# Attention-times-values stage of the feed-forward block: key range split over all four PSUM quadrants, per-head-pair evacuation, and a folding matmul in place of the output transposes

A Trainium2 kernel in raw Bass, reviewed for correctness before it was run.

## The reference

~~~python
import numpy as np
import jax
import jax.numpy as jnp
def _softmax(x, axis=-1):
    return jax.nn.softmax(x, axis=axis)
def _gelu(x):
    return jax.nn.gelu(x, approximate=True)
def _silu(x):
    return jax.nn.silu(x)
def _sigmoid(x):
    return jax.nn.sigmoid(x)
def _layernorm(x, axis=-1, eps=1e-05):
    m = jnp.mean(x, axis=axis, keepdims=True)
    v = jnp.var(x, axis=axis, keepdims=True)
    return (x - m) / jnp.sqrt(v + eps)
def _scatter_add(tgt, idx, src, axis=0):
    return tgt.at[idx].add(src)
def _segment_sum(src, seg, n):
    return jax.ops.segment_sum(src, seg, n)
kernel_name = 'mk_prb_d1_jaxref_r2_1eebad'
def setup_inputs(seed: int=0):
    np.random.seed(seed)
    _w = jnp.asarray
    def _L0_attn_setup():
        import jax, jax.numpy as jnp
        import numpy as np
        N_HEADS = 16
        SEG = 64
        EPS = 1e-06
        def _sigma(x):
            return jax.nn.elu(x) + 1.0
        def _infini_attention(x, W_q, W_k, W_v, W_o, beta_param):
            B, T, D = x.shape
            H = N_HEADS
            dk = D // H
            assert T % SEG == 0
            S = T // SEG
            def proj(W):
                y = (x @ W.T).reshape(B, T, H, dk).transpose(0, 2, 1, 3)
                return y.reshape(B, H, S, SEG, dk).transpose(2, 0, 1, 3, 4)
            Qs, Ks, Vs = (proj(W_q), proj(W_k), proj(W_v))
            beta = jax.nn.sigmoid(beta_param).reshape(1, H, 1, 1)
            causal = jnp.triu(jnp.ones((SEG, SEG), dtype=bool), k=1)
            inv_sqrt_dk = 1.0 / jnp.sqrt(jnp.asarray(dk, x.dtype))
            M0 = jnp.zeros((B, H, dk, dk), dtype=x.dtype)
            z0 = jnp.zeros((B, H, dk), dtype=x.dtype)
            def step(carry, qkv):
                M, z = carry
                q, k, v = qkv
                sq = _sigma(q)
                denom_q = jnp.sum(sq * z[:, :, None, :], axis=-1, keepdims=True) + EPS
                A_mem = jnp.matmul(sq, M) / denom_q
                scores = jnp.matmul(q, jnp.swapaxes(k, -2, -1)) * inv_sqrt_dk
                scores = jnp.where(causal, -jnp.inf, scores)
                A_dot = jnp.matmul(jax.nn.softmax(scores, axis=-1), v)
                A_s = beta * A_mem + (1.0 - beta) * A_dot
                sk = _sigma(k)
                denom_k = jnp.sum(sk * z[:, :, None, :], axis=-1, keepdims=True) + EPS
                V_prev = jnp.matmul(sk, M) / denom_k
                M_new = M + jnp.einsum('bhtk,bhtv->bhkv', sk, v - V_prev)
                z_new = z + jnp.sum(sk, axis=-2)
                return ((M_new, z_new), A_s)
            (M, z), outs = jax.lax.scan(step, (M0, z0), (Qs, Ks, Vs))
            out = outs.transpose(1, 3, 0, 2, 4).reshape(B, S * SEG, H, dk)
            out = outs.transpose(1, 2, 0, 3, 4).reshape(B, H, T, dk)
            out = out.transpose(0, 2, 1, 3).reshape(B, T, D)
            out = out @ W_o.T
            return (out, M.mean(0), z.mean(0))
        def _reference_tuple_inner(x, W_q, W_k, W_v, W_o, beta_param):
            return _infini_attention(x, W_q, W_k, W_v, W_o, beta_param)
        key = jax.random.key(seed)
        kx, kq, kk, kv, ko = jax.random.split(key, 5)
        B, T, D = (4, 2048, 512)
        scale = D ** (-0.5)
        return {'x': jax.random.normal(kx, (B, T, D), dtype=jnp.float32), 'W_q': jax.random.normal(kq, (D, D), dtype=jnp.float32) * scale, 'W_k': jax.random.normal(kk, (D, D), dtype=jnp.float32) * scale, 'W_v': jax.random.normal(kv, (D, D), dtype=jnp.float32) * scale, 'W_o': jax.random.normal(ko, (D, D), dtype=jnp.float32) * scale, 'beta_param': jnp.zeros((N_HEADS,), dtype=jnp.float32)}
    _L0_attn_in = _L0_attn_setup()
    def _L0_ffn_setup():
        import jax, jax.numpy as jnp
        import numpy as np
        B, S, D, H, F = (4, 2048, 512, 16, 2048)
        CAP = 0.125
        ROPE_BASE = 10000.0
        def rmsnorm(x, g):
            return x * jax.lax.rsqrt(jnp.mean(x * x, -1, keepdims=True) + 1e-06) * g
        def rope(t, pos):
            hd = t.shape[-1]
            inv = 1.0 / ROPE_BASE ** (jnp.arange(0, hd, 2, dtype=jnp.float32) / hd)
            f = pos[:, None, :, None].astype(jnp.float32) * inv
            emb = jnp.concatenate([f, f], axis=-1)
            cos, sin = (jnp.cos(emb), jnp.sin(emb))
            rot = jnp.concatenate([-t[..., hd // 2:], t[..., :hd // 2]], axis=-1)
            return t * cos + rot * sin
        key = jax.random.key(seed)
        ks = jax.random.split(key, 9)
        scale = 0.02
        x = jax.random.normal(ks[0], (B, S, D), jnp.float32)
        causal = jnp.where(jnp.tril(jnp.ones((S, S), bool)), 0.0, -1000000000.0).astype(jnp.float32)
        attention_mask = jnp.broadcast_to(causal[None, None], (B, 1, S, S))
        position_ids = jnp.broadcast_to(jnp.arange(S, dtype=jnp.int32), (B, S))
        return {'x': x, 'attention_mask': attention_mask, 'position_ids': position_ids, 'router_w': jax.random.normal(ks[1], (D, 1), jnp.float32) * scale, 'router_b': jnp.zeros((1,), jnp.float32), 'wq': jax.random.normal(ks[2], (D, D), jnp.float32) * scale, 'wk': jax.random.normal(ks[3], (D, D), jnp.float32) * scale, 'wv': jax.random.normal(ks[4], (D, D), jnp.float32) * scale, 'wo': jax.random.normal(ks[5], (D, D), jnp.float32) * scale, 'w1': jax.random.normal(ks[6], (D, F), jnp.float32) * scale, 'w2': jax.random.normal(ks[7], (F, D), jnp.float32) * scale, 'ln1': jnp.ones((D,), jnp.float32), 'ln2': jnp.ones((D,), jnp.float32)}
    _L0_ffn_in = _L0_ffn_setup()
    _d = {'L0_attn_x': _L0_attn_in['x'], 'L0_attn_W_q': _L0_attn_in['W_q'], 'L0_attn_W_k': _L0_attn_in['W_k'], 'L0_attn_W_v': _L0_attn_in['W_v'], 'L0_attn_W_o': _L0_attn_in['W_o'], 'L0_attn_beta_param': _L0_attn_in['beta_param'], 'L0_ffn_attention_mask': _L0_ffn_in['attention_mask'], 'L0_ffn_position_ids': _L0_ffn_in['position_ids'], 'L0_ffn_router_w': _L0_ffn_in['router_w'], 'L0_ffn_router_b': _L0_ffn_in['router_b'], 'L0_ffn_wq': _L0_ffn_in['wq'], 'L0_ffn_wk': _L0_ffn_in['wk'], 'L0_ffn_wv': _L0_ffn_in['wv'], 'L0_ffn_wo': _L0_ffn_in['wo'], 'L0_ffn_w1': _L0_ffn_in['w1'], 'L0_ffn_w2': _L0_ffn_in['w2'], 'L0_ffn_ln1': _L0_ffn_in['ln1'], 'L0_ffn_ln2': _L0_ffn_in['ln2']}
    _x0 = _d['L0_attn_x']
    _d['L0_attn_x'] = jax.random.normal(jax.random.fold_in(jax.random.key(seed), 1), (1, 8192, 512), dtype=_x0.dtype)
    del _x0
    return _d
def reference(L0_attn_x, L0_attn_W_q, L0_attn_W_k, L0_attn_W_v, L0_attn_W_o, L0_attn_beta_param, L0_ffn_attention_mask, L0_ffn_position_ids, L0_ffn_router_w, L0_ffn_router_b, L0_ffn_wq, L0_ffn_wk, L0_ffn_wv, L0_ffn_wo, L0_ffn_w1, L0_ffn_w2, L0_ffn_ln1, L0_ffn_ln2):
    def _L0_attn_ref(x, W_q, W_k, W_v, W_o, beta_param):
        import jax, jax.numpy as jnp
        import numpy as np
        N_HEADS = 16
        SEG = 64
        EPS = 1e-06
        def _sigma(x):
            return jax.nn.elu(x) + 1.0
        def _infini_attention(x, W_q, W_k, W_v, W_o, beta_param):
            B, T, D = x.shape
            H = N_HEADS
            dk = D // H
            assert T % SEG == 0
            S = T // SEG
            def proj(W):
                y = (x @ W.T).reshape(B, T, H, dk).transpose(0, 2, 1, 3)
                return y.reshape(B, H, S, SEG, dk).transpose(2, 0, 1, 3, 4)
            Qs, Ks, Vs = (proj(W_q), proj(W_k), proj(W_v))
            beta = jax.nn.sigmoid(beta_param).reshape(1, H, 1, 1)
            causal = jnp.triu(jnp.ones((SEG, SEG), dtype=bool), k=1)
            inv_sqrt_dk = 1.0 / jnp.sqrt(jnp.asarray(dk, x.dtype))
            M0 = jnp.zeros((B, H, dk, dk), dtype=x.dtype)
            z0 = jnp.zeros((B, H, dk), dtype=x.dtype)
            def step(carry, qkv):
                M, z = carry
                q, k, v = qkv
                sq = _sigma(q)
                denom_q = jnp.sum(sq * z[:, :, None, :], axis=-1, keepdims=True) + EPS
                A_mem = jnp.matmul(sq, M) / denom_q
                scores = jnp.matmul(q, jnp.swapaxes(k, -2, -1)) * inv_sqrt_dk
                scores = jnp.where(causal, -jnp.inf, scores)
                A_dot = jnp.matmul(jax.nn.softmax(scores, axis=-1), v)
                A_s = beta * A_mem + (1.0 - beta) * A_dot
                sk = _sigma(k)
                denom_k = jnp.sum(sk * z[:, :, None, :], axis=-1, keepdims=True) + EPS
                V_prev = jnp.matmul(sk, M) / denom_k
                M_new = M + jnp.einsum('bhtk,bhtv->bhkv', sk, v - V_prev)
                z_new = z + jnp.sum(sk, axis=-2)
                return ((M_new, z_new), A_s)
            (M, z), outs = jax.lax.scan(step, (M0, z0), (Qs, Ks, Vs))
            out = outs.transpose(1, 3, 0, 2, 4).reshape(B, S * SEG, H, dk)
            out = outs.transpose(1, 2, 0, 3, 4).reshape(B, H, T, dk)
            out = out.transpose(0, 2, 1, 3).reshape(B, T, D)
            out = out @ W_o.T
            return (out, M.mean(0), z.mean(0))
        def _reference_tuple_inner(x, W_q, W_k, W_v, W_o, beta_param):
            return _infini_attention(x, W_q, W_k, W_v, W_o, beta_param)
        return _reference_tuple_inner(x, W_q, W_k, W_v, W_o, beta_param)[0]
    def _L0_ffn_ref(x, attention_mask, position_ids, router_w, router_b, wq, wk, wv, wo, w1, w2, ln1, ln2):
        import jax, jax.numpy as jnp
        import numpy as np
        B, S, D, H, F = (4, 2048, 512, 16, 2048)
        CAP = 0.125
        ROPE_BASE = 10000.0
        def rmsnorm(x, g):
            return x * jax.lax.rsqrt(jnp.mean(x * x, -1, keepdims=True) + 1e-06) * g
        def rope(t, pos):
            hd = t.shape[-1]
            inv = 1.0 / ROPE_BASE ** (jnp.arange(0, hd, 2, dtype=jnp.float32) / hd)
            f = pos[:, None, :, None].astype(jnp.float32) * inv
            emb = jnp.concatenate([f, f], axis=-1)
            cos, sin = (jnp.cos(emb), jnp.sin(emb))
            rot = jnp.concatenate([-t[..., hd // 2:], t[..., :hd // 2]], axis=-1)
            return t * cos + rot * sin
        b, s, d = x.shape
        hd = d // H
        weights = (x @ router_w)[..., 0] + router_b[0]
        k = int(CAP * s)
        topv, topi = jax.lax.top_k(weights, k)
        thr = topv[:, -1]
        sel_mask = (weights > thr[:, None]).astype(x.dtype)
        kc = k - 1
        sel_idx = jnp.sort(topi[:, :kc], axis=1)
        bidx = jnp.arange(b)[:, None]
        x_sel = x[bidx, sel_idx]
        pos_sel = position_ids[bidx, sel_idx]
        w_sel = weights[bidx, sel_idx]
        m = attention_mask[:, 0]
        m_sel = m[bidx[:, :, None], sel_idx[:, :, None], sel_idx[:, None, :]]
        hn = rmsnorm(x_sel, ln1)
        def heads(t):
            return t.reshape(b, kc, H, hd).transpose(0, 2, 1, 3)
        q = rope(heads(hn @ wq), pos_sel)
        kk = rope(heads(hn @ wk), pos_sel)
        v = heads(hn @ wv)
        sc = jnp.einsum('bhqd,bhkd->bhqk', q, kk) / np.sqrt(hd).astype(np.float32)
        sc = sc + m_sel[:, None]
        a = jax.nn.softmax(sc, axis=-1)
        o = jnp.einsum('bhqk,bhkd->bhqd', a, v).transpose(0, 2, 1, 3).reshape(b, kc, d) @ wo
        x1 = x_sel + o
        x2 = x1 + jax.nn.gelu(rmsnorm(x1, ln2) @ w1) @ w2
        proc = x2 * w_sel[..., None]
        out = jnp.zeros_like(x).at[bidx, sel_idx].set(proc)
        return out + x * (1.0 - sel_mask)[..., None]
    x = L0_attn_x
    xn = _layernorm(x, axis=-1)
    x = x + _L0_attn_ref(xn, L0_attn_W_q, L0_attn_W_k, L0_attn_W_v, L0_attn_W_o, L0_attn_beta_param) + _L0_ffn_ref(xn, L0_ffn_attention_mask, L0_ffn_position_ids, L0_ffn_router_w, L0_ffn_router_b, L0_ffn_wq, L0_ffn_wk, L0_ffn_wv, L0_ffn_wo, L0_ffn_w1, L0_ffn_w2, L0_ffn_ln1, L0_ffn_ln2)
    return x
_drawn_inputs = setup_inputs
def setup_inputs(seed=0):
    import zlib
    import numpy as np
    out = dict(_drawn_inputs(seed))
    spreads = {'L0_attn_beta_param': (0.0, 2.0), 'L0_ffn_ln1': (1.0, 0.6), 'L0_ffn_ln2': (1.0, 0.6)}
    factors = {'L0_ffn_wq': 8.0, 'L0_ffn_wk': 8.0, 'L0_ffn_wv': 4.283, 'L0_ffn_wo': 4.417}
    for name, (base, spread) in spreads.items():
        noise = np.random.default_rng([zlib.crc32(name.encode()), seed]).standard_normal(out[name].shape)
        drawn = base * np.exp(spread * noise) if base else spread * noise
        out[name] = jnp.asarray(drawn.astype(out[name].dtype))
    for name, factor in factors.items():
        out[name] = (out[name] * factor).astype(out[name].dtype)
    return out
~~~

## The kernel before

This version passed the check below.

Parts that the change does not touch are left out, as marked.

~~~python
from contextlib import ExitStack
import numpy as np
import concourse.bass as bass
from concourse import mybir
F32 = mybir.dt.float32
F32R = mybir.dt.float32r
BF16 = mybir.dt.bfloat16
I32 = mybir.dt.int32
U32 = mybir.dt.uint32
ALU = mybir.AluOpType
ACT = mybir.ActivationFunctionType
AX = mybir.AxisListType
def alone(eng, sem):
    eng.sem_inc(sem, 1)
P = 128
NEG = -1.0e30
MAGIC = 1597463007.0
def bc(t, n):
    return t.rearrange("p (m o) -> p m o", o=1).broadcast_to([t.shape[0], t.shape[1], n])
def bm(t, m):
    return t.rearrange("p (o n) -> p o n", o=1).broadcast_to([t.shape[0], m, t.shape[1]])
def infini_attention(nc, x, wqT, wkT, wvT, woT, beta, router_w, router_b, out, wcol):
    T, D = x.shape
    H = beta.shape[1]
    DK = D // H
    SEG = 64
    G = D // P
    J = P // DK
    TILES = 2
    SEGS = 4
    BT = TILES * P
    NB = T // BT
    VW = DK + 1
    SCALE = float(DK) ** -0.5
    with ExitStack() as ctx:
        def sb(name, shape, dt=F32):
            return ctx.enter_context(nc.sbuf_tensor(name, shape, dt))
        def sem(name):
            return ctx.enter_context(nc.semaphore(name))
# ... lines 40 to 65 left out
        QT = sb("QT", [P, 2, G, BT])
        KT = sb("KT", [P, 2, G, BT])
        SQT = sb("SQT", [P, 2, G, BT])
        SKT = sb("SKT", [P, G, BT])
        ET = sb("ET", [P, 2, 2, BT])
        RT = sb("RT", [P, 2, 2, BT])
        SK = sb("SK", [P, 2, TILES, D])
        DV = sb("DV", [P, 2, TILES, 2, H, VW])
        VS = sb("VS", [P, 2, TILES, H, VW])
        ksum = sb("ksum", [P, G, SEGS])
        Z = sb("Z", [P, 2, SEGS + 1, G])
        Zbd = sb("Zbd", [P, 2, G, 32])
        DT = sb("DT", [P, 512])
# ... lines 79 to 83 left out
        PT = sb("PT", [P, G, 2 * P])
# ... lines 85 to 89 left out
        AT = (sb("AT_high", [P, G, P], F32R), sb("AT_low", [P, G, P], F32R))
        outt = sb("outt", [P, 2, D])
        NA = sb("NA", [P, 2, G, DK])
        M = sb("M", [P, 2, G, DK])
        Mbd = sb("Mbd", [P, 2, G, P])
        proj = [ctx.enter_context(nc.psum_tensor(f"proj{i}", [P, 512], F32)) for i in range(2)]
        S = ctx.enter_context(nc.psum_tensor("S", [P, J, 512], F32))
        AB = ctx.enter_context(nc.psum_tensor("AB", [P, 2, G, 2, DK], F32))
        AM = ctx.enter_context(nc.psum_tensor("AM", [P, 512], F32))
# ... lines 99 to 138 left out
        ORDER = (["AST1", "OUT1", "KT0", "KT1", "V1", "SK1", "DEN", "DNT", "OUT0"],
                 ["QT0", "QT1", "AST0", "V0", "SK0", "XT0", "XT1"])
        FIRST = (["XF1", "QT1", "KT1", "V1", "SK1", "DEN", "DNT"],
# ... lines 142 to 176 left out
        PAIRS = NB // 2 - 1
# ... lines 178 to 181 left out
        def _(sp):
# ... lines 183 to 193 left out
            def store(h, n, a, name):
# ... lines 195 to 197 left out
                sp.sem_inc(s_of, 1)
            def half(m, p, first=False, ln=True, stage1=True):
                if ln:
                    sp.wait_ge(s_xu, m + 1)
# ... lines 202 to 288 left out
        def _(act):
# ... lines 290 to 324 left out
            def a_t(h, a):
                bank, _ = got(act, f"AST{a}", h)
                copy(AT[0][:, :, :], bank[:, :].rearrange("p (g t) -> p g t", g=G)).then_inc(s_ah, 1)
            def half(m, p, first=False, ln=True, stage1=True):
                pn = 1 - p
                prob(m, 0)
# ... lines 331 to 385 left out
        def _(dve):
# ... lines 387 to 460 left out
            def reciprocals(pn):
                N = 2 * TILES * H
# ... lines 463 to 486 left out
            def softmax_part(m, a):
                dve.wait_ge(s_pv, m * 2 + (a + 1))
                dve.wait_ge(s_as, m * 2 + a + 1)
                O = S[:, :, a * 256:a * 256 + G * VW].rearrange("p j (g d) -> p j g d", g=G)
# ... lines 491 to 505 left out
            def router(p, col):
# ... lines 507 to 509 left out
                link(dve.tensor_copy(col, wt[:, :]))
            def half(m, i, p, first=False, ln=True, stage1=True):
                pn = 1 - p
                n2 = (m + 1) * 2 if stage1 else None
# ... lines 514 to 612 left out
        def _(pe):
# ... lines 614 to 623 left out
            PARTS = ((0, 0), (0, 1), (1, 0))
            def feature(m, name, w, k, before=None, half=None):
                if before is not None:
                    for x in (0, 1):
# ... lines 628 to 729 left out
            def pv(m, mh, p, a, gs):
# ... lines 731 to 745 left out
                if gs[-1] == G - 1:
                    ins.then_inc(s_pv, 1)
            def as_transposes(h, n, a):
                pe.wait_ge(s_as, n + 2)
                bank, full = take(pe, f"AST{a}", h)
                for g in range(G):
                    ins = pe.transpose(bank[:, g * P:g * P + P], As[:, g * P:g * P + P], ident[:, :])
                ins.then_inc(full, 1)
            def out_proj(h, a):
# ... lines 755 to 760 left out
                ins.then_inc(full, 1)
            def half(m, mh, p, first=False, ln=True, stage1=True):
                pn = 1 - p
                n = m + 1 if stage1 else None
                n2 = (m + 1) * 2 if stage1 else None
                if stage1:
                    feature(m, "QT", wq, 0, ("XT", None if m == 0 else m - 1), half=0)
                if not first:
                    as_transposes(m, m * 2 - 1, 1)
# ... lines 770 to 843 left out
            scores(0, 0, 1)
            half(0, 0, 0, first=True)
            half(1, 0, 1)
            for i in range(1, PAIRS):
# ... lines 848 to 853 left out
def select_tokens(nc, w, thr, idx, K, weights, rows, l1, ident, inv, freq):
    NT = w.shape[1]
    N = P * NT
    Q = K // P
    BIG = 65536.0
    KNEG = float(N - K + 1)
    ROUND = 12582912.0
    STEPS = [(28, 7)] + [(s, 15) for s in range(24, -1, -4)]
    PART = 16
    PARTS = NT // PART
    with ExitStack() as ctx:
        def sb(name, shape, dt=F32):
            return ctx.enter_context(nc.sbuf_tensor(name, shape, dt))
        def sem(name):
            return ctx.enter_context(nc.semaphore(name))
        onesP = sb("onesP", [P, P])
        before = sb("before", [P, P])
        oneT = sb("oneT", [P, NT])
        laneu = sb("laneu", [P, P], U32)
# ... lines 873 to 906 left out
        pc = ctx.enter_context(nc.psum_tensor("pc", [P, 512], F32))
        pp = ctx.enter_context(nc.psum_tensor("pp", [P, 512], F32))
        pt = ctx.enter_context(nc.psum_tensor("pt", [P, 512], F32))
        pl = ctx.enter_context(nc.psum_tensor("pl", [P, 512], F32))
# ... lines 911 to 926 left out
        def _(pool):
# ... lines 928 to 932 left out
            for n, (s, _) in enumerate(STEPS):
                pool.memset(weight[:, n, :], float(2 ** s))
            pool.memset(before[:, :], 1.0).then_inc(s_k0, 1)
            pool.wait_ge(s_k0, 1)
            pool.affine_select(out=before[:, :], in_=before[:, :], compare_op=ALU.is_gt, fill=0.0,
                               base=0, pattern=[[1, P]], channel_multiplier=-1).then_inc(s_k, 1)
            pool.wait_ge(s_k, 1)
            for c in range(len(freq)):
                pool.memset(inv[:, c:c + 1], float(freq[c]))
            pool.memset(ident[:, :], 0.0).then_inc(s_diag, 1)
            pool.wait_ge(s_diag, 1)
            pool.affine_select(out=ident[:, :], in_=ident[:, :], compare_op=ALU.not_equal, fill=1.0,
                               base=0, pattern=[[-1, P]], channel_multiplier=1)
        @block.sync
# ... lines 947 to 953 left out
        def _(act):
            act.wait_ge(s_rows, 16 * len(rows))
            for n, (raw, high, _) in enumerate(weights):
                act.wait_ge(s_wd[n], 16)
                for c in range(raw.shape[1]):
                    act.activation(raw[:, c, :], raw[:, c, :], ACT.Copy, scale=l1[:, c:c + 1]).then_inc(s_scaled, 1)
                act.wait_ge(s_scaled, (n + 1) * raw.shape[1])
                act.activation(high[:, :, :], raw, ACT.Copy).then_inc(s_high, 1)
            act.wait_ge(s_high, len(weights))
        @block.tensor
        def _(pe):
            pe.wait_ge(s_k, 1)
            def total(n, c):
                pe.wait_ge(s_cnt, n + 1)
                pe.matmul(pc[:, 0:c], onesP[:, :], cnt[:, 0:c], start=True, stop=True).then_inc(s_tot, 1)
            total(0, 2)
            for n, (_, c) in enumerate(STEPS):
                total(n + 1, c)
            total(len(STEPS) + 1, 2)
            for n, x in enumerate((eq, chosen)):
                pe.wait_ge(s_x, n + 1)
                pe.matmul(pp[:, 0:NT], before[:, :], x[:, :], start=True, stop=True)
                pe.matmul(pt[:, 0:NT], onesP[:, :], x[:, :], start=True, stop=True).then_inc(s_pre, 1)
            for c in range(PARTS):
                pe.wait_ge(s_line, c + 1)
# ... lines 979 to 984 left out
        def _(dve):
# ... lines 986 to 1057 left out
            link(dve.tensor_copy(idx[:, :], entry[:, :]))
def rsqrt(dve, link, y, v, t, steps=4, guess=True):
    if guess:
        link(dve.tensor_scalar(y.bitcast(I32), v.bitcast(I32), -0.5, MAGIC, ALU.mult, ALU.add))
# ... lines 1062 to 1065 left out
def feed_forward(nc, x, maskT, positions, router_w, router_b, wq_d, wk_d, wv_d, wo_d, w1_d, w2_d, ln1, ln2,
                 w, thr, idx, out, cols_dram):
    D = x.shape[1]
    F = w1_d.shape[1]
    C = maskT.shape[0]
    H, DK = 16, 32
    Q = idx.shape[1]
    K = Q * P
    G = D // P
    J = P // DK
    CC = C // P
    FC = F // P
    HF = DK // 2
    INV = 1.0 / np.sqrt(np.float32(DK))
    freq = (np.float32(1.0) / np.float32(10000.0) ** (np.arange(0, DK, 2, dtype=np.float32) / np.float32(DK)))
    TWO_PI = 2.0 * np.pi
# ... lines 1082 to 1084 left out
    ROUND = 12582912.0
    PI = float(np.nextafter(np.float32(np.pi), np.float32(0)))
    with ExitStack() as ctx:
        def sb(name, shape, dt=F32, c=ctx):
            return c.enter_context(nc.sbuf_tensor(name, shape, dt))
        def sem(name, c=ctx):
            return c.enter_context(nc.semaphore(name))
        ident = sb("ident2", [P, P])
        xs = sb("xs", [P, Q, D])
        nab = sb("nab", [P, Q])
# ... lines 1095 to 1105 left out
        KS = sb("KS", [P, H, K], F32R, c=mid)
        V = sb("V2", [P, Q, D], c=mid)
        with ExitStack() as c1:
# ... lines 1109 to 1115 left out
            KEY, QUERY, VALUE = 0, 1, 2
            select_tokens(nc, w, thr, idx, K,
                          [(raw[n], high[n], d) for n, d in ((KEY, wk_d), (QUERY, wq_d), (VALUE, wv_d))],
                          [(l1[:, :], ln1),
                           (l2[:, :], ln2.broadcast_to([P, D])),
                           (rw[:, :], router_w.rearrange("d a -> a d").broadcast_to([P, D])),
                           (rb[:, :], router_b.broadcast_to([P, 1]))],
                          l1, ident, inv, freq)
            mcol = x1T[:, 0:2, :]
            mrow = x1T[:, 2:4, :]
# ... lines 1126 to 1147 left out
            bank = [c1.enter_context(nc.psum_tensor(f"fb{i}", [P, 512], F32)) for i in range(6)]
            tb = [c1.enter_context(nc.psum_tensor(f"ft{i}", [P, 512], F32)) for i in range(2)]
# ... lines 1150 to 1171 left out
            FIRST = 2
            EARLY = (slice(0, FIRST), slice(FIRST, Q))
            GROUPS = (slice(0, 2), slice(2, 4), slice(4, Q))
            UNITS = 2 * Q
# ... lines 1176 to 1190 left out
            def _(pool):
# ... lines 1192 to 1194 left out
                def places(q):
                    pool.indirect_dma_start(pos[:, q:q + 1], None, positions,
                                            bass.IndirectOffsetOnAxis(ap=cidx[:, q:q + 1], axis=0))\
                        .then_inc(s_pos[0 if q < FIRST else 1], 16)
                for q in range(FIRST):
                    rows(q)
# ... lines 1201 to 1218 left out
            def _(act):
                def masks(t, place):
# ... lines 1221 to 1224 left out
                    for e in range(2):
                        n = 2 * u + e
                        act.wait_ge(s_mt, n + 1)
                        if u >= 2 and e == 0:
                            act.wait_ge(s_mw[hh], 16 * (u // 2))
                        act.activation(mcol[:, hh, e * 512:e * 512 + 512], tb[n % 2][:, :], ACT.Copy).then_inc(s_mc, 1)
                def high_h(t):
                    act.wait_ge(s_ht, t + 1)
                    if t > 0:
                        act.wait_ge(s_q, 3 * t)
                    act.activation(hnT[0][:, :, :], bank[0][:, :].rearrange("p (g k) -> p g k", g=G), ACT.Copy)\
                       .then_inc(s_hh, 1)
                def waves(n):
# ... lines 1238 to 1241 left out
                def stacks(t, gs):
                    cols = slice(t * P, t * P + P)
                    for g in gs:
                        act.wait_ge(s_rt, G * t + g + 1)
                        act.activation(KS[:, 4 * g:4 * g + 4, cols],
                                       bank[4 + g % 2][:, :].rearrange("p (h k) -> p h k", h=4), ACT.Copy)\
                           .then_inc(s_kt, 1)
                high_h(0)
                waves(0)
                for t in range(Q):
                    masks(t, 0)
                    act.wait_ge(s_r, 2 * t + 1)
                    if t > 0:
                        act.wait_ge(s_rt, G * t)
                    act.activation(kst[:, :, 0:4:2, :], stacked(krow[:, :]), ACT.Copy).then_inc(s_kh, 1)
                    masks(t, 1)
                    if t + 1 < Q:
                        high_h(t + 1)
                    act.wait_ge(s_q, 3 * t + 3)
                    act.activation(V[:, t, :], bank[3][:, :], ACT.Copy).then_inc(s_vc, 1)
                    stacks(t, (0, 1))
                    masks(t, 2)
# ... lines 1264 to 1267 left out
            def _(dve):
# ... lines 1269 to 1328 left out
                def turned(t, n):
                    u = 0 if n == QUERY else 1
                    dve.wait_ge(s_q, 3 * t + n + 1)
                    dve.wait_ge(s_r, 2 * t + n)
# ... lines 1333 to 1338 left out
                    link(dve.tensor_tensor(q4[:, :, 1, :], b4[:, :, 0, :], bm(sins[:, u, t, :], H), ALU.mult))
                    dve.tensor_tensor(qrow[:, t, :] if n == QUERY else krow[:, :], qa[:, :], qb[:, :],
                                      ALU.add).then_inc(s_r, 1)
                link(dve.tensor_scalar(cidx[:, :], idx[:, :], float(C - 1), None, ALU.min))
# ... lines 1343 to 1384 left out
            def _(pe):
                PARTS = ((0, 0), (1, 0), (0, 1))
                def masks(t, place):
# ... lines 1388 to 1391 left out
                    for e in range(2):
# ... lines 1393 to 1395 left out
                        for c in range(4):
                            o = (4 * e + c) * P
                            ins = pe.transpose(tb[n % 2][:, c * P:c * P + P], mrow[:, u % 2, o:o + P], ident[:, :])
                        ins.then_inc(s_mt, 1)
                def turn_h(t):
# ... lines 1401 to 1403 left out
                    for g in range(G):
                        ins = pe.transpose(bank[0][:, g * P:g * P + P], hn[:, g * P:g * P + P], ident[:, :])
                    ins.then_inc(s_ht, 1)
                def project(t, n):
# ... lines 1408 to 1413 left out
                    for m, (hx, hw) in enumerate(PARTS):
                        w_ = low[n] if hw else high[n]
                        if t == 0 and hw:
                            pe.wait_ge(s_low, n + 1)
# ... lines 1418 to 1421 left out
                def stacks(t, gs):
                    pe.wait_ge(s_kl, t + 1)
                    for g in gs:
# ... lines 1425 to 1427 left out
                        for j in range(4):
                            h = 4 * g + j
                            ins = pe.transpose(bank[4 + g % 2][:, j * P:j * P + P],
                                               kst[:, h, :, :].rearrange("p u d -> p (u d)").bitcast(F32), ident[:, :])
                        ins.then_inc(s_rt, 1)
                turn_h(0)
# ... lines 1434 to 1442 left out
                    masks(t, 2)
                    stacks(t, (2, 3))
        with ExitStack() as c2_:
            wo = sb("wo2", [P, G, D], c=c2_)
            QS = sb("QS", [P, H, P], F32R, c=c2_)
            qst = sb("qst", [P, H, 4, DK], F32R, c=c2_)
            mc = sb("mc", [P, 2, K], c=c2_)
            Sm = sb("Sm", [P, 4, K], c=c2_)
            mxs = sb("mxs", [P, 4, 2], c=c2_)
            rsum = sb("rsum", [P, 2, H], c=c2_)
            rinv = sb("rinv", [P, H], c=c2_)
            PTs = sb("PTs", [P, 4, Q, P], c=c2_)
            OTs = sb("OTs", [P, G, P], c=c2_)
            On = sb("On", [P, D], c=c2_)
            OnT = sb("OnT", [P, G, P], c=c2_)
            x1c = sb("x1c", [P, D], c=c2_)
            h2 = sb("h2", [P, D], c=c2_)
            m1 = sb("m1", [P, 1], c=c2_)
            v1 = sb("v1", [P, 1], c=c2_)
            r1 = sb("r1", [P, 1], c=c2_)
            t1 = sb("t1", [P, 1], c=c2_)
            Sp = [c2_.enter_context(nc.psum_tensor(f"Sp{i}", [P, 1024], F32)) for i in range(2)]
            Tp = [c2_.enter_context(nc.psum_tensor(f"Tp{i}", [P, 512], F32)) for i in range(2)]
            Op = c2_.enter_context(nc.psum_tensor("Op", [P, 512], F32))
            Wp = c2_.enter_context(nc.psum_tensor("Wp", [P, 512], F32))
# ... lines 1468 to 1479 left out
            s_td = sem("s_td", c2_)
            s_pv = sem("s_pv2", c2_)
            s_oc = sem("s_oc", c2_)
            s_on = sem("s_on", c2_)
            s_or = sem("s_or", c2_)
            s_ot = sem("s_ot", c2_)
            s_otc = sem("s_otc", c2_)
            s_wo = sem("s_wo", c2_)
            s_xc = sem("s_xc", c2_)
            s_h2 = sem("s_h2", c2_)
            s_h2t = sem("s_h2t", c2_)
            s_x1 = sem("s_x1", c2_)
            s_dv = sem("s_dv", c2_)
            KC = K - 1
            HP = H // 2
            def tile(t):
                return slice(t, t + 1) if isinstance(t, int) else bass.ds(t, 1)
            def cols(t):
                return slice(t * P, t * P + P) if isinstance(t, int) else bass.ds(t * P, P)
            block = c2_.enter_context(nc.Block())
            @block.sync
            def _(sp):
                sp.dma_start(wo[:, :, :], wo_d.rearrange("(c p) n -> p c n", p=P)).then_inc(s_w, 16)
            @block.gpsimd
            def _(pool):
                for t in range(Q):
                    if t >= 2:
# ... lines 1507 to 1510 left out
                for b in range(2):
                    pool.wait_ge(s_mg[b], 16 * (Q // 2))
            def q_rows(t):
                return qrow[:, tile(t), :].rearrange("p o (h d) -> p h o d", d=DK).broadcast_to([P, H, 2, DK])
            @block.scalar
            def _(act):
                def take_t(t, h):
                    act.wait_ge(s_t, t * (2 * H) + (2 * h + 1))
                    if t or h >= 2:
                        act.wait_ge(s_pv, t * HP + h // 2)
                    act.activation(PTs[:, h % 4, 0:4, :], Tp[0][:, :].rearrange("p (k q) -> p k q", k=4),
                                   ACT.Copy).then_inc(s_ta, 1)
                def take_o(t, g):
                    act.wait_ge(s_pv, t * HP + (2 * g + 3))
                    act.activation(OTs[:, g, :], Op[:, 0:P], ACT.Copy).then_inc(s_oc, 1)
                def stack(t):
                    act.activation(qst[:, :, 0:2, :], q_rows(t), ACT.Copy).then_inc(s_qh, 1)
                def take_stack(t, g):
                    act.wait_ge(s_qp, t * G + (g + 1))
                    act.activation(QS[:, 4 * g:4 * g + 4, :], Wp[:, :].rearrange("p (h k) -> p h k", h=4),
                                   ACT.Copy).then_inc(s_qs, 1)
                def take_on(t):
                    act.wait_ge(s_ot, t + 1)
                    act.activation(OnT[:, :, :], Wp[:, :].rearrange("p (g k) -> p g k", g=G), ACT.Copy).then_inc(s_otc, 1)
                def take_x1(t):
                    act.wait_ge(s_h2t, t + 1)
                    act.activation(x1T[:, :, cols(t)], Wp[:, :].rearrange("p (g k) -> p g k", g=G),
                                   ACT.Copy).then_inc(s_x1, 1)
                def heads(t, b, before=True, after=True):
                    for h in range(H):
                        act.wait_ge(s_sm, t * H + (h + 2))
                        act.activation(Sm[:, h % 4, 0:KC], Sm[:, h % 4, 0:KC], ACT.Exp, bias=mxs[:, h % 4, 1:2],
                                       accum_out=rsum[:, b, h:h + 1]).then_inc(s_e, 1)
                        if h == 2 and before:
                            take_o(t - 1, G - 1)
                        if h in (6, 10, 14):
                            take_o(t, h // 4 - 1)
                        if h > 0:
                            take_t(t, h - 1)
                        elif before:
                            take_t(t - 1, H - 1)
                        if h == 1 and before and t >= 2:
                            take_x1(t - 2)
                        if h == 6 and before:
                            take_on(t - 1)
                        if h == 3 and after:
                            stack(t + 1)
                        if h in (9, 10, 11, 13) and after:
                            take_stack(t + 1, min(h - 9, 3))
                act.sem_inc(s_ta, 1)
                act.sem_inc(s_oc, 1)
                stack(0)
                for g in range(G):
                    take_stack(0, g)
                heads(0, 0, before=False)
                for t in range(1, Q):
                    heads(t, t % 2, after=t < Q - 1)
                take_t(Q - 1, H - 1)
                take_x1(Q - 2)
                take_o(Q - 1, G - 1)
                take_on(Q - 1)
                take_x1(Q - 1)
            @block.vector
            def _(dve):
                done = [0]
                def link(ins):
                    done[0] += 1
                    ins.then_inc(s_dv, 1)
                    dve.wait_ge(s_dv, done[0])
                def take_t(t, h):
                    dve.wait_ge(s_t, t * (2 * H) + (2 * h + 2))
                    if t or h >= 2:
                        dve.wait_ge(s_pv, t * HP + h // 2)
                    dve.tensor_copy(PTs[:, h % 4, 4:8, :], Tp[1][:, :].rearrange("p (k q) -> p k q", k=4))\
                       .then_inc(s_td, 1)
                def stack(t):
# ... lines 1587 to 1593 left out
                def attention_rows(t):
                    dve.wait_ge(s_on, t + 1)
                    dve.tensor_tensor(On[:, :].rearrange("p (h d) -> p h d", h=H),
                                      Wp[:, :].rearrange("p (h d) -> p h d", h=H), bc(rinv[:, :], DK),
                                      ALU.mult).then_inc(s_or, 1)
                def second_norm(t, step):
                    if step == 0:
                        dve.wait_ge(s_wo, t + 1)
                        link(dve.tensor_tensor(x1c[:, :], Wp[:, :], xs[:, tile(t), :].rearrange("p o d -> p (o d)"),
                                               ALU.add))
                        dve.tensor_copy(xs2[:, tile(t), :].rearrange("p o d -> p (o d)"), x1c[:, :]).then_inc(s_xc, 1)
# ... lines 1605 to 1609 left out
                    elif step < 4:
                        rsqrt(dve, link, r1[:, :], v1[:, :], t1[:, :], 2, False)
                    else:
                        dve.scalar_tensor_tensor(out=h2[:, :], in0=x1c[:, :], scalar=r1[:, 0:1], in1=l2[:, :],
                                                 op0=ALU.mult, op1=ALU.mult).then_inc(s_h2, 1)
                def keep(q):
                    link(dve.tensor_scalar(xs[:, q, :], xs[:, q, :], nab[:, q:q + 1], None, ALU.mult))
                    link(dve.scalar_tensor_tensor(out=xs[:, q, :], in0=xs2[:, q, :], scalar=wsel[:, q:q + 1],
                                                  in1=xs[:, q, :], op0=ALU.mult, op1=ALU.add))
                def heads(t, th, b, before=True, after=True):
                    dve.wait_ge(s_mg[b], th * 16 + 16)
                    for h in range(H):
                        dve.wait_ge(s_s, t * H + (h + 1))
                        if before or h >= 4:
                            dve.wait_ge(s_t, t * (2 * H) + 2 * (h - 3))
                        alone(dve, s_alone)
# ... lines 1626 to 1629 left out
                        if h > 1:
                            take_t(t, h - 2)
                        elif before:
                            take_t(t - 1, H - 2 + h)
                            if h == 1:
                                weights(t - 1, 1 - b)
                        if h == 4 and before:
                            attention_rows(t - 1)
                        if 8 <= h < 13 and before:
                            second_norm(t - 1, h - 8)
                        if h == 5 and after:
                            stack(t + 1)
                        if not after and (h < Q - 2 or h == 13):
                            keep(min(h, Q - 2))
                dve.sem_inc(s_sm, 1)
                dve.sem_inc(s_td, 1)
                dve.memset(Sm[:, :, KC:K], 0.0)
                stack(0)
                heads(0, 0, 0, before=False)
                for t in range(1, Q):
                    heads(t, t // 2, t % 2, after=t < Q - 1)
                take_t(Q - 1, H - 2)
                take_t(Q - 1, H - 1)
                weights(Q - 1, 1)
                attention_rows(Q - 1)
                for step in range(5):
                    second_norm(Q - 1, step)
                keep(Q - 1)
            @block.tensor
            def _(pe):
                def score(t, h):
# ... lines 1661 to 1663 left out
                    for u in range(2):
                        ins = pe.matmul(Sp[h % 2][:, u * 512:u * 512 + 512], QS[:, h, :],
                                        KS[:, h, u * 512:u * 512 + 512], start=True, stop=True)
                    ins.then_inc(s_s, 1)
                def turn_p(t, h):
                    pe.wait_ge(s_e, t * H + (h + 1))
                    pe.wait_ge(s_ta, t * H + (h + 1))
                    for k in range(4):
                        ins = pe.transpose(Tp[0][:, k * P:k * P + P], Sm[:, h % 4, k * P:k * P + P], ident[:, :])
                    ins.then_inc(s_t, 1)
                    pe.wait_ge(s_td, t * H + (h + 1))
                    for k in range(4, 8):
                        ins = pe.transpose(Tp[1][:, (k - 4) * P:(k - 4) * P + P],
                                           Sm[:, h % 4, k * P:k * P + P], ident[:, :])
                    ins.then_inc(s_t, 1)
                def values(t, pair):
                    g = pair // 2
                    pe.wait_ge(s_ta, t * H + (2 * pair + 3))
                    pe.wait_ge(s_td, t * H + (2 * pair + 3))
                    if pair % 2 == 0:
                        pe.wait_ge(s_oc, t * G + (g + 1))
                    for k in range(Q):
                        n = P if k < Q - 1 else P - 1
                        for e in range(2):
                            h = 2 * pair + e
                            j = h % 4
                            ins = pe.matmul(Op[DK * j:DK * j + DK, 0:P], V[0:n, k, h * DK:h * DK + DK],
                                            PTs[0:n, j, k, :], start=k == 0, stop=k == Q - 1)
                    ins.then_inc(s_pv, 1)
                def back(t):
                    pe.wait_ge(s_oc, t * G + (G + 1))
                    if t:
                        pe.wait_ge(s_x1, t)
                    for g in range(G):
                        ins = pe.transpose(Wp[:, g * P:g * P + P], OTs[:, g, :], ident[:, :])
                    ins.then_inc(s_on, 1)
                def again(t):
                    pe.wait_ge(s_or, t + 1)
                    for g in range(G):
                        ins = pe.transpose(Wp[:, g * P:g * P + P], On[:, g * P:g * P + P], ident[:, :])
                    ins.then_inc(s_ot, 1)
                def project(t):
                    pe.wait_ge(s_otc, t + 1)
                    for g in range(G):
                        ins = pe.matmul(Wp[:, :], OnT[:, g, :], wo[:, g, :], start=g == 0, stop=g == G - 1)
                    ins.then_inc(s_wo, 1)
                def norm_t(t, stacks=False):
# ... lines 1711 to 1713 left out
                    for g in range(G):
                        ins = pe.transpose(Wp[:, g * P:g * P + P], h2[:, g * P:g * P + P], ident[:, :])
                    ins.then_inc(s_h2t, 1)
                def stack(t, g, first=False):
                    if g == 0:
                        pe.wait_ge(s_ql, t + 1)
                        if not first:
                            pe.wait_ge(s_xc, t - 1)
                    else:
                        pe.wait_ge(s_qs, t * G + g)
                    for j in range(4):
                        ins = pe.transpose(Wp[:, j * P:j * P + P],
                                           qst[:, 4 * g + j, :, :].rearrange("p u d -> p (u d)").bitcast(F32),
                                           ident[:, :])
                    ins.then_inc(s_qp, 1)
                def heads(t, before=True, after=True):
                    for h in range(H):
                        if h + 2 < H:
# ... lines 1732 to 1734 left out
                        if h > 0:
                            turn_p(t, h - 1)
                        elif before:
                            turn_p(t - 1, H - 1)
                        if h % 2 and h > 1:
                            values(t, (h - 3) // 2)
                        elif h == 1 and before:
                            values(t - 1, HP - 1)
                        if before and h == 3:
                            back(t - 1)
                        if before and h == 5:
                            again(t - 1)
                        if before and h == 7:
                            project(t - 1)
                        if after and h in (9, 10, 11, 13):
                            stack(t + 1, min(h - 9, 3), first=not before)
                        if before and h == 15:
                            norm_t(t - 1, after)
                pe.sem_inc(s_pv, 1)
                for g in range(G):
                    stack(0, g, first=True)
                score(0, 0)
                score(0, 1)
                pe.wait_ge(s_w, 16)
                heads(0, before=False)
                for t in range(1, Q):
                    heads(t, after=t < Q - 1)
                turn_p(Q - 1, H - 1)
                values(Q - 1, HP - 1)
                back(Q - 1)
                again(Q - 1)
                project(Q - 1)
                norm_t(Q - 1)
        mid.close()
        mlp(nc, xs, xs2, x1T, wsel, w1_d, w2_d, idx, out)
def mlp(nc, rest, fin, x1T, wsel, w1_d, w2_d, idx, out):
    Q = rest.shape[1]
    D = rest.shape[2]
    F = w1_d.shape[1]
    K = Q * P
    G = D // P
    FC = F // P
    NT = 2 * P
    U = K // NT
    QU = NT // P
    PAIRS = FC // 2
    PARTS = ((0, 0), (0, 1), (1, 0))
    with ExitStack() as ctx:
        def sb(name, shape, dt=F32):
            return ctx.enter_context(nc.sbuf_tensor(name, shape, dt))
        def sem(name):
            return ctx.enter_context(nc.semaphore(name))
# ... lines 1787 to 1791 left out
        hb = [ctx.enter_context(nc.psum_tensor(f"hb{i}", [P, 2 * NT], F32)) for i in range(4)]
        yb = [ctx.enter_context(nc.psum_tensor(f"yb{i}", [P, D], F32)) for i in range(4)]
        SLOTS = 4
# ... lines 1795 to 1820 left out
        def place(n):
            o = (n % SLOTS) * 2
            raw = fin[:, o:o + 2, :]
            c = sources[n][0][0].shape[1]
            return raw if c == 2 else raw.rearrange("p a n -> p (a n)").rearrange("p (c n) -> p c n", c=c)
        block = ctx.enter_context(nc.Block())
        @block.sync
# ... lines 1828 to 1870 left out
        def _(act):
            def high(n):
                act.wait_ge(s_wd[n % SLOTS], 16 * (n // SLOTS + 1))
                act.activation(sources[n][0][0], place(n), ACT.Copy).then_inc(s_wh, 1)
            def high_x(u):
                if u > 0:
                    act.wait_ge(s_h, u * PAIRS)
                act.activation(xT[0][:, :, :], x1T[:, :, u * NT:u * NT + NT], ACT.Copy).then_inc(s_xh, 1)
            high_x(0)
            high(0)
# ... lines 1881 to 1935 left out
        def _(pool):
# ... lines 1937 to 1942 left out
            for q in range(Q):
# ... lines 1944 to 1946 left out
                pool.indirect_dma_start(out, bass.IndirectOffsetOnAxis(ap=idx[:, q:q + 1], axis=0),
                                        fin[:, q, :], None).then_inc(s_o if q > 0 else s_o0, 16)
            pool.wait_ge(s_o, 16 * (Q - 1))
def build(nc, x, wqT, wkT, wvT, woT, beta, maskT, positions, router_w, router_b, wq, wk, wv, wo, w1, w2, ln1, ln2,
          out):
    T = x.shape[0]
    K = T // 8
    cols_dram = nc.dram_tensor("mask_columns", [maskT.shape[0], K], F32, kind="Internal").ap()
    with ExitStack() as ctx:
        w = ctx.enter_context(nc.sbuf_tensor("w", [P, T // P], F32))
        thr = ctx.enter_context(nc.sbuf_tensor("thr", [P, 1], F32))
        idx = ctx.enter_context(nc.sbuf_tensor("idx", [P, K // P], U32))
# ... lines 1959 to 1961 left out
def kernel(**inputs):
# ... lines 1963 to 1981 left out
    args = [nc.dram_tensor(k, v.shape, _mybir.dt.from_np(v.dtype), kind="ExternalInput").ap()
            for k, v in arrays.items()]
    rows = arrays["in_x"].shape
    args.append(nc.dram_tensor("out_rows", rows, F32, kind="ExternalOutput").ap())
# ... lines 1986 to 1989 left out
~~~

## The change

Each head pair used to occupy only two of the four 32-partition column groups of `Op`, so half the array's columns stood idle. The new code splits the eight key tiles into two halves and lets the two heads times two halves fill all four groups at once. Each pair is evacuated to its own slot of `OTs`. The matmul that turns the result back to rows multiplies by `fold`, two stacked 64-wide identities, so it transposes and adds the two halves in one step.

~~~diff
--- before.py
+++ after.py
@@ -1451,9 +1451,11 @@
             mxs = sb("mxs", [P, 4, 2], c=c2_)
             rsum = sb("rsum", [P, 2, H], c=c2_)
             rinv = sb("rinv", [P, H], c=c2_)
             PTs = sb("PTs", [P, 4, Q, P], c=c2_)
-            OTs = sb("OTs", [P, G, P], c=c2_)
+            HP = H // 2
+            OTs = sb("OTs", [P, HP, P], c=c2_)
+            fold = sb("fold", [P, 2 * DK], c=c2_)
             On = sb("On", [P, D], c=c2_)
             OnT = sb("OnT", [P, G, P], c=c2_)
             x1c = sb("x1c", [P, D], c=c2_)
             h2 = sb("h2", [P, D], c=c2_)
@@ -1489,10 +1491,10 @@
             s_h2 = sem("s_h2", c2_)
             s_h2t = sem("s_h2t", c2_)
             s_x1 = sem("s_x1", c2_)
             s_dv = sem("s_dv", c2_)
+            s_fold = sem("s_fold", c2_)
             KC = K - 1
-            HP = H // 2
             def tile(t):
                 return slice(t, t + 1) if isinstance(t, int) else bass.ds(t, 1)
             def cols(t):
                 return slice(t * P, t * P + P) if isinstance(t, int) else bass.ds(t * P, P)
@@ -1519,11 +1521,13 @@
                     if t or h >= 2:
                         act.wait_ge(s_pv, t * HP + h // 2)
                     act.activation(PTs[:, h % 4, 0:4, :], Tp[0][:, :].rearrange("p (k q) -> p k q", k=4),
                                    ACT.Copy).then_inc(s_ta, 1)
-                def take_o(t, g):
-                    act.wait_ge(s_pv, t * HP + (2 * g + 3))
-                    act.activation(OTs[:, g, :], Op[:, 0:P], ACT.Copy).then_inc(s_oc, 1)
+                def take_o(t, pair):
+                    act.wait_ge(s_pv, t * HP + (pair + 2))
+                    if t and pair == 0:
+                        act.wait_ge(s_on, t)
+                    act.activation(OTs[:, pair, :], Op[:, 0:P], ACT.Copy).then_inc(s_oc, 1)
                 def stack(t):
                     act.activation(qst[:, :, 0:2, :], q_rows(t), ACT.Copy).then_inc(s_qh, 1)
                 def take_stack(t, g):
                     act.wait_ge(s_qp, t * G + (g + 1))
@@ -1540,12 +1544,12 @@
                     for h in range(H):
                         act.wait_ge(s_sm, t * H + (h + 2))
                         act.activation(Sm[:, h % 4, 0:KC], Sm[:, h % 4, 0:KC], ACT.Exp, bias=mxs[:, h % 4, 1:2],
                                        accum_out=rsum[:, b, h:h + 1]).then_inc(s_e, 1)
-                        if h == 2 and before:
-                            take_o(t - 1, G - 1)
-                        if h in (6, 10, 14):
-                            take_o(t, h // 4 - 1)
+                        if h in (0, 2) and before:
+                            take_o(t - 1, HP - 2 + h // 2)
+                        if h >= 4 and h % 2 == 0:
+                            take_o(t, (h - 4) // 2)
                         if h > 0:
                             take_t(t, h - 1)
                         elif before:
                             take_t(t - 1, H - 1)
@@ -1566,9 +1570,10 @@
                 for t in range(1, Q):
                     heads(t, t % 2, after=t < Q - 1)
                 take_t(Q - 1, H - 1)
                 take_x1(Q - 2)
-                take_o(Q - 1, G - 1)
+                take_o(Q - 1, HP - 2)
+                take_o(Q - 1, HP - 1)
                 take_on(Q - 1)
                 take_x1(Q - 1)
             @block.vector
             def _(dve):
@@ -1643,8 +1648,9 @@
                             keep(min(h, Q - 2))
                 dve.sem_inc(s_sm, 1)
                 dve.sem_inc(s_td, 1)
                 dve.memset(Sm[:, :, KC:K], 0.0)
+                dve.tensor_tensor(fold[:, :], ident[:, 0:2 * DK], ident[:, 2 * DK:4 * DK], ALU.add).then_inc(s_fold, 1)
                 stack(0)
                 heads(0, 0, 0, before=False)
                 for t in range(1, Q):
                     heads(t, t // 2, t % 2, after=t < Q - 1)
@@ -1676,27 +1682,28 @@
                         ins = pe.transpose(Tp[1][:, (k - 4) * P:(k - 4) * P + P],
                                            Sm[:, h % 4, k * P:k * P + P], ident[:, :])
                     ins.then_inc(s_t, 1)
                 def values(t, pair):
-                    g = pair // 2
                     pe.wait_ge(s_ta, t * H + (2 * pair + 3))
                     pe.wait_ge(s_td, t * H + (2 * pair + 3))
-                    if pair % 2 == 0:
-                        pe.wait_ge(s_oc, t * G + (g + 1))
-                    for k in range(Q):
-                        n = P if k < Q - 1 else P - 1
-                        for e in range(2):
-                            h = 2 * pair + e
-                            j = h % 4
-                            ins = pe.matmul(Op[DK * j:DK * j + DK, 0:P], V[0:n, k, h * DK:h * DK + DK],
-                                            PTs[0:n, j, k, :], start=k == 0, stop=k == Q - 1)
+                    pe.wait_ge(s_oc, t * HP + (pair + 1))
+                    for i in range(Q // 2):
+                        for half in range(2):
+                            k = half * (Q // 2) + i
+                            n = P if k < Q - 1 else P - 1
+                            for e in range(2):
+                                h = 2 * pair + e
+                                o = (2 * half + e) * DK
+                                ins = pe.matmul(Op[o:o + DK, 0:P], V[0:n, k, h * DK:h * DK + DK],
+                                                PTs[0:n, h % 4, k, :], start=i == 0, stop=i == Q // 2 - 1)
                     ins.then_inc(s_pv, 1)
                 def back(t):
-                    pe.wait_ge(s_oc, t * G + (G + 1))
+                    pe.wait_ge(s_oc, t * HP + (HP + 1))
                     if t:
                         pe.wait_ge(s_x1, t)
-                    for g in range(G):
-                        ins = pe.transpose(Wp[:, g * P:g * P + P], OTs[:, g, :], ident[:, :])
+                    for pair in range(HP):
+                        ins = pe.matmul(Wp[:, pair * 2 * DK:pair * 2 * DK + 2 * DK], OTs[:, pair, :], fold[:, :],
+                                        start=True, stop=True)
                     ins.then_inc(s_on, 1)
                 def again(t):
                     pe.wait_ge(s_or, t + 1)
                     for g in range(G):
@@ -1755,8 +1762,9 @@
                     stack(0, g, first=True)
                 score(0, 0)
                 score(0, 1)
                 pe.wait_ge(s_w, 16)
+                pe.wait_ge(s_fold, 1)
                 heads(0, before=False)
                 for t in range(1, Q):
                     heads(t, after=t < Q - 1)
                 turn_p(Q - 1, H - 1)
~~~

## The check

The check is the build for the chip, then a run in the instruction-level simulator with its race detector on. The run must end, and the outputs must be finite and agree with the reference within bounds. The ways it can end:

A. it passes
B. a data race: two accesses to the same memory (SBUF, PSUM or DRAM) that nothing orders, a PSUM bank conflict among them
C. a semaphore race: a wait that different increments can meet, or an increment or clear that is not ordered with a wait and can change what the wait sees
D. deadlock or hang: instructions wait on each other for ever, whether the build finds the cycle, the simulator stops, or the run times out
E. NaN or inf turns up in an output or on the way
F. wrong values: finite, but they differ from the reference by more than the check allows
G. a read of memory that was never written or still holds another tile's data, or an access out of bounds
H. the build refuses the kernel: no space, an operand or instruction that the hardware rules do not allow, or a check of the builder such as low-precision accumulation
I. the chip stops the program with an error

## The review, before the run

Numbers used: K = 1024, Q = 8, H = 16, HP = 8, G = 4, DK = 32.

**Index algebra.** `o = (2 * half + e) * DK` puts head 2·pair+e, half 0, on partitions 32e and half 1 on 64+32e. `fold` is `ident[:, 0:64] + ident[:, 64:128]`, so it is 1 where p = c or p = c+64. `back` therefore writes row q, columns 64·pair + 32e + d, with the sum of both halves. That is column h·32+d, the layout `attention_rows` already reads. Eight slices of 64 fill the 512 columns of `Wp`.

**Key coverage.** k = half·4+i visits 0..7 once each, and only k = 7 uses n = 127, as before. `PTs[0:n, h % 4, k, :]` keeps the old slot rule.

**Accumulation bits.** Four groups are open in one bank, each in its own quadrant, with `start=i == 0` on each group's first matmul. The Trainium skill's PSUM page says groups in different quadrants of one bank are independent. In `back`, each start clears bits but not data, and nothing accumulates across slices.

**Op, PE to ACT.** `s_pv` starts at 1, so after `values(t,pair)` it is 8t+pair+2, which is what `take_o` waits for. `s_oc` starts at 1, so before `values(t,pair)` it must be 8t+pair+1, the wait in the code. Every evacuation reads 128 partitions, and all four quadrants are now written for every pair, so there is no stale or unwritten read.

**OTs, ACT to PE and back.** `back(t)` waits for 8t+9, which covers all eight evacuations. The overwrite is the new danger: `take_o(t,0)` now follows `values(t,0)`, which PE issues before `back(t-1)`. The added `act.wait_ge(s_on, t)` closes it, because `back(t-1)` brings `s_on` to t. Later pairs follow in ACT order.

**Deadlock.**
- `take_o(t,pair)` sits at ACT h = 2·pair+4 for pairs 0..5. Pairs 6 and 7 sit at h = 0 and 2 of the next tile.
- `values(t,pair)` sits at PE h = 2·pair+3, with pair 7 at h = 1 of the next tile. It needs `take_t(t,2·pair+1)` from ACT h = 2·pair+2 and `take_o` of the previous pair, both earlier in ACT order.
- `values(t-1,7)` at PE h = 1 needs `take_o(t-1,6)` and `take_t(t-1,15)` from ACT h = 0.
- `back(t-1)` at PE h = 3 needs `take_o(t-1,7)` from ACT h = 2 and `take_x1(t-2)` from ACT h = 1. ACT waits for `s_on` only at h = 4, so no cycle appears.
- In the tail, `values(7,7)` needs `s_oc` of 64, which is 1+56+7, reached by `take_o(Q - 1, HP - 2)`. ACT issues it before waiting for pair 7.

**PTs reuse.** Both `take_t` functions wait for 8t+h//2, which is the end of the pair four heads back. The count of `s_pv` per tile is unchanged.

**fold and ident.** DVE writes `fold` once and increments `s_fold`; PE waits for it before `heads(0, ...)`. `ident` was finished in an earlier block and is only read here. Both inputs start at the same partition.

**Wp.** The waits on `s_x1`, `s_or`, `s_wo` and `s_qs` keep their meaning. `back(0)` still follows the last `take_stack(1,3)`, through ACT order and `s_oc`.

**Numerics.** The fold is fp32 by 0/1 weights, and only the summation order changes. A bad query column could not leak into another, because queries are output rows.

**Least trusted: SBUF space.** `OTs` grows by 2 KiB and `fold` adds 256 B. Visible c2_ tensors total about 78.3 KB per partition. KS, V, xs, xs2, x1T, l2, ident and the small ones add about 134 KB if `qrow` shares xs2's memory. The total is near 212.3 KB. The skill's SBUF page gives about 208 KiB (212,992 B) usable, so it fits by some hundreds of bytes. The earlier version would not have fitted with a separate `qrow`, so sharing is likely. One more 2 KiB row among the hidden declarations would break the build.

Chances: A 82%, B 3%, C 1%, D 2%, E 1%, F 2%, G 1%, H 7%, I 1%.

Forecast: A

## The result

The version passed the check. It also gave the right result on a Trainium2 chip.

## An earlier try

An earlier version of this change failed with a data race:

~~~text
RaceCondition: Single-core race (core 0)
WRITE(OTs) without proper synchronization with prior op READ(OTs) which is PE instruction #16259, but this WRITE is only synchronized with PE instructions through #16258.
Prior Instruction I-29769 :  PE Matmult wait:S[s_oc]>=9 out=[dt.float32@Wp_set:[[512, 128], [1, 64]]] in=[dt.float32@fold_set:[[64, 128], [1, 64]], dt.float32@OTs_set:[[1024, 128], [1, 128]]] start_tensor_calc=True stop_tensor_calc=True tile_size=(128, 128) tile_position=(0, 0) 
Current Instruction I-26984 : ACT Activation wait:S[s_pv2]>=10 out=[dt.float32@OTs_set:[[1024, 128], [1, 128]]] in=[dt.float32@Op_set:[[512, 128], [1, 128]], 0, 1, 0] func=ActivationFunctionType.Copy  update:S[s_oc]++1
~~~

From that version to this one:

~~~diff
--- before.py
+++ after.py
@@ -1518,18 +1518,20 @@
             def _(act):
                 def take_t(t, h):
                     act.wait_ge(s_t, t * (2 * H) + (2 * h + 1))
                     if t or h >= 2:
                         act.wait_ge(s_pv, t * HP + h // 2)
                     act.activation(PTs[:, h % 4, 0:4, :], Tp[0][:, :].rearrange("p (k q) -> p k q", k=4),
                                    ACT.Copy).then_inc(s_ta, 1)
                 def take_o(t, pair):
                     act.wait_ge(s_pv, t * HP + (pair + 2))
+                    if t and pair == 0:
+                        act.wait_ge(s_on, t)
                     act.activation(OTs[:, pair, :], Op[:, 0:P], ACT.Copy).then_inc(s_oc, 1)
                 def stack(t):
                     act.activation(qst[:, :, 0:2, :], q_rows(t), ACT.Copy).then_inc(s_qh, 1)
                 def take_stack(t, g):
                     act.wait_ge(s_qp, t * G + (g + 1))
                     act.activation(QS[:, 4 * g:4 * g + 4, :], Wp[:, :].rearrange("p (h k) -> p h k", h=4),
                                    ACT.Copy).then_inc(s_qs, 1)
                 def take_on(t):
                     act.wait_ge(s_ot, t + 1)
~~~

## Which parts matter

Each of these was run through the same check:

- the change without its part at lines 1523 to 1547 (from `def take_o(t, g):`) of the kernel before: deadlocked ("DeadlockException: Deadlock detected! / simulate(): machine quiescent with 41 timeline(s) still parked — deadlock: /   core 0 I-26823: parked on SemWait { wait: SyncWait { sync_type: semaphore, id: 204, ant_name: Some("s_sm"), wait_mode: sem_ge_imm, wait_value: Some(17), wait_reg: None }, receive_overhead_ns: 8 }")
- the change without its part at lines 1680 to 1759 (from `g = pair // 2`) of the kernel before: read memory that it had not written, or went out of bounds ("RuntimeError: Attempt to read data for psum tensor Op (id: 22) accessed memory that's potentially conflicting with /   - ft0 (line 1149, ")

## Why

**The `OTs` overwrite is the place that had already failed once.** In the kernel before, `take_o(t, 0)` waited for `s_pv` at 8t+3, which is `values(t,1)`. PE issues `values(t,1)` at h = 5, after `back(t-1)` at h = 3. That wait therefore also covered the reads of `OTs` in `back(t-1)`, although no line said so.

The new `take_o(t, 0)` waits for 8t+2, which is `values(t,0)`. PE issues that at h = 3, just before `back(t-1)` in the same trip, so the cover is gone.

The earlier try shows this exactly. Its ACT write has `wait:S[s_pv2]>=10`, which is t = 1, pair 0. The PE read it clashes with has `wait:S[s_oc]>=9`, which is the first matmul of `back(0)`. The write was ordered only through instruction #16258 and the read is #16259, one instruction later.

The added lines
`if t and pair == 0:` / `act.wait_ge(s_on, t)`
order the write after the last matmul of `back(t-1)`. Pairs 1 to 7 of the tile follow pair 0 in ACT order.

**The added wait closes no cycle.** ACT waits for `s_on` at h = 4 of tile t. `back(t-1)` needs `s_oc` at 8t+1, whose last increment is `take_o(t-1,7)` at ACT h = 2. For t of at least 2 it also needs `take_x1(t-2)` at ACT h = 1. Both come earlier in ACT order than the wait, and the run ended.

**The `s_oc` and `s_pv` protocol must change on both engines together.** With the ACT part left out the run deadlocked. By count, the old `take_o(0,0)` sits at ACT h = 6 and waits for `s_pv` at 3, which needs `values(0,1)`. The new `values(0,1)` sits at PE h = 5 and waits for `s_oc` at 2. `s_oc` holds only its initial 1, and its next increment is that same `take_o`.

PE then never reaches `turn_p(0,5)` at h = 6, which DVE's `take_t(0,5)` at h = 7 waits for, so by count DVE stops with `s_sm` at 9. That agrees with the parked wait for 17. The message prints one of 41 waiters, so the cycle itself comes from the counts and not from the tool.

**Every evacuation reads all 128 partitions of `Op`, so every pair must write all four quadrants.** The new offset `o = (2 * half + e) * DK` gives 0, 32, 64 and 96.

With the PE part left out, the old offsets put pair 0 on partitions 0 to 63 only. That run failed with "Attempt to read data for psum tensor Op" and named `ft0`, a bank of an earlier scope. This fits the first evacuation reading partitions 64 to 127 before any matmul into `Op` had written them. The message does not name the trip.

**Four accumulation groups are open at once in one bank.** Each has its own 32-partition quadrant and its own `start=i == 0`. The Trainium skill's PSUM page says that a start clears written-bits only in the bank and quadrants that the matmul writes, so the groups do not clear each other. Interleaving the two halves of one head in one quadrant, each with its own start, would break this, because the second start clears the bits of the first half's open group; not run.

**The fold keeps the layout.** `fold` is 1 where p = c or p = c+64. Slice `pair` of `Wp` therefore holds heads 2·pair and 2·pair+1 with their halves added, in the order `attention_rows` reads. The values agreed in the simulator and on the chip.

**Not settled.** No run isolates the per-pair wait `pe.wait_ge(s_oc, t * HP + (pair + 1))`, the wait on `s_fold`, or the tail call `take_o(Q - 1, HP - 2)`. The spare SBUF space is unknown; the build only shows that the extra 2304 bytes per partition fit. No time was shown, so whether filling four column groups is faster is open.

## On a chip

A simulator pass leaves open whether the chip's written-bits really keep four interleaved groups of one PSUM bank apart by quadrant; the Trainium skill's PSUM page reports them independent as measured, and the right result on Trainium2 agrees. Nothing shown speaks to the speed.

## The review in hindsight

The forecast was right. The deciding step was "The overwrite is the new danger: `take_o(t,0)` now follows `values(t,0)`, which PE issues before `back(t-1)`", closed with the added `act.wait_ge(s_on, t)`. The earlier try failed at exactly that pair of accesses, with the values 10 and 9 that the review's formulas give.

"all four quadrants are now written for every pair, so there is no stale or unwritten read" also proved necessary: with the old PE part the run stopped on a read of `Op`.

The deadlock walk placed waiter and holder in order on both engines, and it held. What the review did not say is why the kernel before needed no such wait: its `s_pv` target of 8t+3 lay behind `back(t-1)` in PE order. The SBUF estimate leaned on a guess that `qrow` shares memory; the build shows that there was room, not that the guess was right.

## What to carry to other kernels

When a consumer is moved earlier or made finer, list every buffer that its old, later wait protected by the producer's program order; a semaphore target one step lower can drop a guard that no line names. Change the increments per trip and the waits on all engines together, since one side left in the old unit can deadlock, as with the old ACT part here, or let a read through too early, as with the old PE part. When an evacuation reads a whole PSUM tile, check that the writes before each evacuation, not only the sum of all of them, cover every partition it reads.
